# A change to a kernel

A Trainium2 kernel in Tile. Each change is traced through the code before it is run; then its result is given, and at the end why.

## The inputs

From the reference program:

~~~python
kernel_name = 'mk_macaron_d2_jaxref_r8_4e11c7'
~~~

The reference program's inputs, by name, type and shape:

~~~text
L0_attn_hidden_states: float32 [1, 1024, 512]
L0_attn_w_qkv: float32 [768, 512]
L0_attn_b_qkv: float32 [768]
L0_attn_w_dense: float32 [512, 512]
L0_attn_b_dense: float32 [512]
L0_ffn_gate_w: float32 [16, 512]
L0_ffn_bias: float32 [16]
L0_ffn_Wg: float32 [16, 256, 512]
L0_ffn_Wu: float32 [16, 256, 512]
L0_ffn_Wd: float32 [16, 512, 256]
L0_ffn_Sg: float32 [256, 512]
L0_ffn_Su: float32 [256, 512]
L0_ffn_Sd: float32 [512, 256]
L1_attn_Wqkv: float32 [512, 384]
L1_attn_bqkv: float32 [384]
L1_attn_Wo: float32 [128, 512]
L1_attn_bo: float32 [512]
L1_ffn_up: float32 [16, 32, 128]
L1_ffn_down: float32 [16, 128, 32]
L1_ffn_perm: int32 [512]
~~~

## The kernel

This version passes the check below. Parts that the changes do not touch are left out, as marked.

~~~python
from contextlib import ExitStack, contextmanager, nullcontext
import concourse.bass as bass
import concourse.tile as tile
from concourse import mybir
from concourse.masks import make_identity
from concourse._compat import with_exitstack
F32 = mybir.dt.float32
F32R = mybir.dt.float32r
BF16 = mybir.dt.bfloat16
F16 = mybir.dt.float16
I32 = mybir.dt.int32
AF = mybir.ActivationFunctionType
ALU = mybir.AluOpType
AX = mybir.AxisListType
PSUM = bass.MemoryType.PSUM
DRAM = bass.MemoryType.DRAM
P = 128
NT = 8
S = NT * P
H = 512
KC = H // P
E = 16
I = 256
TOPK = 4
EPS = 1e-5
NEG = -3.0e38
SLOTS = 47
SW = 48
XW = H + E
# ... lines 30 to 53 left out
):
    nc = tc.nc
    const = ctx.enter_context(tc.tile_pool(name="const", bufs=1))
    small = ctx.enter_context(tc.tile_pool(name="small", bufs=4))
    xnp = ctx.enter_context(tc.tile_pool(name="xn", bufs=2))
    dram = ctx.enter_context(tc.tile_pool(name="dram", bufs=1, space=DRAM))
    psum = {}
    @contextmanager
    def psum_pools(**bufs):
        with ExitStack() as st:
            for tag, (banks, n) in bufs.items():
                pool = st.enter_context(tc.tile_pool(name="ps" + tag, bufs=n, space=PSUM))
                psum[tag] = (pool, banks)
            yield
    def ptile(tag):
        pool, banks = psum[tag]
        shape = [P, 512] if banks == 1 else [P, banks, 512]
        return pool.tile(shape, F32, tag=tag, name="p" + tag)
    def tile_a():
        return ptile("A")
    def tile_b():
        return ptile("B")
    def tile_c():
        return ptile("C")
    def split(hi, lo, src):
        nc.scalar.copy(hi, src)
        nc.vector.tensor_tensor(lo, src, hi.bitcast(F32), ALU.subtract)
    def product(out, terms):
        n = len(terms)
        for i, (ah, al, bh, bl) in enumerate(terms):
            nc.tensor.matmul(out, lhsT=ah, rhs=bh, start=(i == 0), stop=False)
            nc.tensor.matmul(out, lhsT=ah, rhs=bl, start=False, stop=False)
            nc.tensor.matmul(out, lhsT=al, rhs=bh, start=False, stop=(i == n - 1))
    x_sb = const.tile([P, NT, H], F32, name="x_sb")
# ... lines 88 to 91 left out
    ident = const.tile([P, P], F32, name="ident")
    make_identity(nc, ident)
    mhalf = const.tile([P, 1], F32, name="mhalf")
    nc.gpsimd.memset(mhalf, -0.5)
    wg_sb = const.tile([P, KC, E], F32, name="wg_sb")
    nc.scalar.dma_start(out=wg_sb, in_=w_gate)
    wg_h = const.tile([P, KC, E], F32R, name="wg_h")
    wg_l = const.tile([P, KC, E], F32R, name="wg_l")
    split(wg_h, wg_l, wg_sb)
    bg_sb = const.tile([P, E], F32, name="bg_sb")
    nc.scalar.dma_start(out=bg_sb, in_=b_gate.partition_broadcast(P))
    before = const.tile([P, P], BF16, name="before")
# ... lines 104 to 108 left out
    ones = const.tile([P, P], BF16, name="ones")
    nc.gpsimd.memset(ones, 1.0)
    def counter(name, n, dtype, base=0, channel=0, step=1):
        ti = small.tile([P, n], I32, tag=name + "_i", name=name + "_i", bufs=1)
        nc.gpsimd.iota(ti, pattern=[[step, n]], base=base, channel_multiplier=channel)
        tf = const.tile([P, n], dtype, name=name)
        nc.vector.tensor_copy(tf, ti)
        return tf
# ... lines 117 to 123 left out
    x_rows = dram.tile([S + P, XW], F32, name="x_rows")
    y_rows = dram.tile([S + P, H], F32, name="y_rows")
    zero = const.tile([P, XW], F32, name="zero")
    nc.gpsimd.memset(zero, 0.0)
    nc.scalar.dma_start(out=x_rows[S : S + P, :], in_=zero)
    cmask = const.tile([P, P], BF16, name="cmask")
# ... lines 130 to 134 left out
    ident_b = const.tile([P, P], BF16, name="ident_b")
    ident_r = const.tile([P, P], F32R, name="ident_r")
# ... lines 137 to 139 left out
    early = early_stack.enter_context(tc.tile_pool(name="early", bufs=1))
    wqkv_h = early.tile([P, KC, 768], F32R, name="wqkv_h")
    wqkv_l = early.tile([P, KC, 768], F32R, name="wqkv_l")
    bqkv_sb = early.tile([P, 768], F32, name="bqkv_sb")
    wd_h = early.tile([P, KC, H], F32R, name="wd_h")
    wd_l = early.tile([P, KC, H], F32R, name="wd_l")
    bd_sb = early.tile([P, H], F32, name="bd_sb")
    cos_sb = early.tile([P, NT, 16], F32, name="cos_sb")
    sin_sb = early.tile([P, NT, 16], F32, name="sin_sb")
    def load_early(pool):
        for c in range(KC):
            for src, hi, lo in ((w_qkv, wqkv_h, wqkv_l), (w_dense, wd_h, wd_l)):
                n = src.shape[-1]
                raw = pool.tile([P, 768], F32, tag="raw", name="raw")
                nc.sync.dma_start(out=raw[:, :n], in_=src[:, c, :])
                split(hi[:, c, :], lo[:, c, :], raw[:, :n])
        nc.sync.dma_start(out=bqkv_sb, in_=b_qkv.partition_broadcast(P))
        nc.sync.dma_start(out=cos_sb, in_=cos_t)
        nc.sync.dma_start(out=sin_sb, in_=sin_t)
        nc.sync.dma_start(out=bd_sb, in_=b_dense.partition_broadcast(P))
    late = {}
    def load_late(pool):
        def new(name, shape, dtype=F32):
            late[name] = pool.tile(shape, dtype, name=name)
            return late[name]
        up_sb = new("up", [P, 4, 4, P])
        nc.gpsimd.memset(up_sb, 0.0)
        for j in range(4):
            rows = bass.ts(j, 32)
            nc.sync.dma_start(out=up_sb[rows, j], in_=up[rows])
        nc.sync.dma_start(out=new("down", [P, 16, 32]), in_=down)
        nc.sync.dma_start(out=new("w1", [P, KC, 384]), in_=w_qkv1)
        nc.sync.dma_start(out=new("bqk1", [P, 2]), in_=b_qk1)
        nc.sync.dma_start(out=new("bv1", [P, P]), in_=b_v1.partition_broadcast(P))
        nc.sync.dma_start(out=new("wo1", [P, H]), in_=w_o1)
        nc.sync.dma_start(out=new("bo1", [P, H]), in_=b_o1.partition_broadcast(P))
        pm = new("pm", [P, KC, H], F32R)
        pmt = new("pmt", [P, KC, H], F32R)
        with tc.tile_pool(name="perm", bufs=1) as pp:
            prow_i = pp.tile([P, H], I32, name="prow_i")
            pcol_i = pp.tile([P, KC], I32, name="pcol_i")
            nc.sync.dma_start(out=prow_i, in_=perm_row.partition_broadcast(P))
            nc.sync.dma_start(out=pcol_i, in_=perm_col)
            irow_i = pp.tile([P, H], I32, name="irow_i")
            icol_i = pp.tile([P, KC], I32, name="icol_i")
            nc.gpsimd.iota(irow_i, pattern=[[1, H]], base=0, channel_multiplier=0)
            nc.gpsimd.iota(icol_i, pattern=[[P, KC]], base=0, channel_multiplier=1)
            prow = pp.tile([P, H], F32, name="prow")
            pcol = pp.tile([P, KC], F32, name="pcol")
            irow = pp.tile([P, H], F32, name="irow")
            icol = pp.tile([P, KC], F32, name="icol")
            for dst, src in ((prow, prow_i), (pcol, pcol_i), (irow, irow_i), (icol, icol_i)):
                nc.vector.tensor_copy(dst, src)
            for c in range(KC):
                nc.vector.tensor_scalar(
                    pm[:, c, :], prow, icol[:, c : c + 1], None, ALU.is_equal
                )
                nc.vector.tensor_scalar(
                    pmt[:, c, :], irow, pcol[:, c : c + 1], None, ALU.is_equal
                )
    def layernorm_t(t, hi, lo, rows=None):
        st = small.tile([P, 6], F32, tag="st", name="st")
        mv = small.tile([P, 2], F32, tag="mv", name="mv")
        rstd = small.tile([P, 1], F32, tag="rstd", name="rstd")
        nc.vector.bn_stats(st, x_sb[:, t, :])
        nc.vector.bn_aggr(mv, st)
        nc.vector.tensor_scalar_add(rstd, mv[:, 1:2], EPS)
        nc.gpsimd.tensor_tensor(rstd, rstd, mhalf, ALU.pow)
        xn = xnp.tile([P, H], F32, tag="xn", name="xn")
        nc.vector.tensor_scalar(
            xn, x_sb[:, t, :], mv[:, 0:1], rstd, ALU.subtract, ALU.mult
        )
        if rows is not None:
            nc.sync.dma_start(out=rows[bass.ts(t, P), 0:H], in_=xn)
        ps = tile_c()
        for c in range(KC):
            nc.tensor.transpose(ps[:, bass.ts(c, P)], xn[:, bass.ts(c, P)], ident)
        split(hi, lo, ps.rearrange("p (c q) -> p c q", c=KC))
    def layernorm_all(pool, rows=None):
        xh = pool.tile([P, KC, S], F32R, name="xh")
        xl = pool.tile([P, KC, S], F32R, name="xl")
        for t in range(NT):
            tok = bass.ts(t, P)
            layernorm_t(t, xh[:, :, tok], xl[:, :, tok], rows)
        return xh, xl
    def ffn0(load_more):
        with ExitStack() as st:
            fp = st.enter_context(tc.tile_pool(name="f0", bufs=2))
            gp = st.enter_context(tc.tile_pool(name="f0g", bufs=1))
            st.enter_context(psum_pools(G=(1, 2), C=(1, 2), R=(1, 2), Y=(1, 2)))
            raw_gu = [gp.tile([P, 2048], F32, name=f"raw_gu{i}") for i in range(2)]
            raw_d = [gp.tile([P, 1024], F32, name=f"raw_d{i}") for i in range(2)]
            nc.sync.dma_start(out=raw_gu[1], in_=w_exp[E, :, 0:2048])
            nc.sync.dma_start(out=raw_d[1], in_=w_exp[E, :, 2048:3072])
            def split_gu(raw):
                wh = fp.tile([P, KC, 512], F32R, tag="wh", name="wh")
                wl = fp.tile([P, KC, 512], F32R, tag="wl", name="wl")
                for c in range(KC):
                    split(wh[:, c, :], wl[:, c, :], raw[:, bass.ts(c, 512)])
                return wh, wl
            xh, xl = layernorm_all(gp, x_rows)
            for t in range(NT):
                nc.scalar.dma_start(out=y_rows[bass.ts(t, P), :], in_=zero[:, 0:H])
# ... lines 243 to 245 left out
            rp = rs.enter_context(tc.tile_pool(name="f0r", bufs=1))
            scT = rp.tile([E, S], F32, name="scT")
            for n in range(2):
                ps = ptile("R")
                tok = bass.ts(n, 512)
                product(
                    ps[0:E, :],
                    [(wg_h[:, c, :], wg_l[:, c, :], xh[:, c, tok], xl[:, c, tok]) for c in range(KC)],
                )
                nc.scalar.activation(scT[:, tok], ps[0:E, :], AF.Sigmoid)
            ps = ptile("R")
            for t in range(NT):
                nc.tensor.transpose(
                    ps[:, bass.ts(t, E)], scT[:, bass.ts(t, P)], ident[0:E, 0:E]
                )
            full = [P, NT, E]
            sc = rp.tile(full, F32, name="sc")
# ... lines 263 to 266 left out
            def running(v, n, tag):
                k = 1
                while k < n:
                    w = rp.tile(list(v.shape), F32, tag=f"{tag}{k}", name=f"{tag}{k}")
                    nc.vector.tensor_copy(w[..., 0:k], v[..., 0:k])
                    nc.vector.tensor_tensor(w[..., k:n], v[..., k:n], v[..., 0 : n - k], ALU.add)
                    v = w
                    k *= 2
                return v
            top = rp.tile([P, NT, 8], F32, name="top")
# ... lines 277 to 279 left out
            above = rp.tile(full, F32, name="above")
            equal = rp.tile(full, F32, name="equal")
            nc.vector.tensor_tensor(above, sc, fourth, ALU.is_gt)
            nc.vector.tensor_tensor(equal, sc, fourth, ALU.is_equal)
            room = rp.tile([P, NT], F32, name="room")
# ... lines 285 to 290 left out
            chosen = rp.tile([P, NT + 1, E], BF16, name="chosen")
# ... lines 292 to 304 left out
            cw = rp.tile(full, F32, name="cw")
            den = rp.tile([P, NT], F32, name="den")
# ... lines 307 to 316 left out
            cnt_i = rp.tile([P, E], I32, name="cnt_i")
            n_slots = rp.tile([P, E], F32, name="n_slots")
# ... lines 319 to 322 left out
            first = rp.tile([P, E], F32, name="first")
            nc.vector.tensor_sub(first, upto, n_slots)
            last = rp.tile([P, 1], F32, name="last")
            slot = rp.tile([P, SW], F32, name="slot")
            nc.vector.tensor_scalar_add(last, upto[:, E - 1 : E], -1.0)
            nc.vector.tensor_scalar(slot, slot_row, last, None, ALU.min)
            past = rp.tile([P, SW, E], F32, name="past")
            expert = rp.tile([P, SW], F32, name="expert")
# ... lines 331 to 335 left out
            expert_i = gp.tile([1, SW], I32, name="expert_i")
            nc.vector.tensor_copy(expert_i, expert[0:1, :])
            fresh = gp.tile([1, SW], I32, name="fresh")
# ... lines 339 to 342 left out
            pos = rp.tile(full, F32, name="pos")
# ... lines 344 to 349 left out
            pick = rp.tile([P, NT, TOPK, E], F32, name="pick")
# ... lines 351 to 355 left out
            row = rp.tile([P, NT, TOPK], F32, name="row")
            nc.vector.tensor_reduce(row, pick, AX.X, ALU.add)
            row_i = rp.tile([P, NT, TOPK], I32, name="row_i")
            part_i = rp.tile([P, NT, TOPK], I32, name="part_i")
            lo = rp.tile([P, NT, TOPK], F32, name="lo")
            hi = rp.tile([P, NT, TOPK], F32, name="hi")
            val = rp.tile([P, NT, TOPK], F32, name="val")
# ... lines 363 to 371 left out
            for t in range(NT):
                for k in range(TOPK):
                    at = rp.tile([P, P], F16, tag="at", name="at", bufs=4)
                    of = rp.tile([P, SW], F16, tag="of", name="of", bufs=4)
# ... lines 376 to 384 left out
            token = gp.tile([P, SW], I32, name="token")
            nc.vector.tensor_scalar(token, pt[:, 0:SW], pad_col, None, ALU.add)
            is_expert = gp.tile([P, SW, E], F32, name="is_expert")
# ... lines 388 to 392 left out
            sp = st.enter_context(tc.tile_pool(name="f0s", bufs=2))
            issued = {}
            def load(s, ring, lo, n, regs):
                issued[s] = nc.sync.dma_start(
                    out=ring[s % 2],
                    in_=w_exp[bass.ds(regs[0], 1), :, bass.ds(lo, n)].rearrange("o p f -> (o p) f"),
                    cond=(regs[1] > 0),
                )
            def load_gu(s):
                with tc.issue_after(issued[s - 2].ins) if s >= 2 else nullcontext():
                    e = nc.sync.value_load(expert_i[0:1, s : s + 1], min_val=0, max_val=E - 1)
                    f = nc.sync.value_load(fresh[0:1, s : s + 1], min_val=0, max_val=1)
                load(s, raw_gu, 0, 2048, (e, f))
                return e, f
            def load_d(s, e, f):
                load(s, raw_d, 2048, 1024, (e, f))
            def gather(s):
                g = sp.tile([P, XW], F32, tag="g", name="g", bufs=4)
                nc.gpsimd.indirect_dma_start(
                    g, None, x_rows[:, :],
                    bass.IndirectOffsetOnAxis(ap=token[:, s : s + 1], axis=0),
                )
                return g
            def transposed(g, s):
                ps = ptile("C")
                for c in range(KC):
                    nc.tensor.transpose(ps[:, bass.ts(c, P)], g[:, bass.ts(c, P)], ident)
                gh = sp.tile([P, KC, P], F32R, tag="gh", name="gh")
                gl = sp.tile([P, KC, P], F32R, tag="gl", name="gl")
                split(gh, gl, ps.rearrange("p (c q) -> p c q", c=KC))
                junk = sp.tile([P, E], F32, tag="junk", name="junk")
                w = sp.tile([P, 1], F32, tag="w", name="w", bufs=4)
# ... lines 425 to 428 left out
            def gate_up(lh, ll, wts):
                pg = ptile("G")
                product(pg, [(lh[:, c, :], ll[:, c, :], wts[0][:, c, :], wts[1][:, c, :]) for c in range(KC)])
                sg = fp.tile([P, I], F32, tag="sg", name="sg")
                nc.scalar.activation(sg, pg[:, 0:I], AF.Silu)
                z = fp.tile([P, I], F32, tag="z", name="z")
                nc.vector.tensor_mul(z, sg, pg[:, I : 2 * I])
                return z
            def project(z, wd):
# ... lines 438 to 440 left out
                zT = fp.tile([P, I], F32, tag="zT", name="zT")
                nc.scalar.copy(zT, pz[:, 0:I])
                def finish():
                    py = ptile("Y")
                    for ic in range(2):
                        nc.tensor.matmul(
                            py, lhsT=zT[:, bass.ts(ic, P)], rhs=wd[:, bass.ts(ic, 512)],
                            start=(ic == 0), stop=(ic == 1),
                        )
                    return py
                return finish
            def add_shared(py, t):
                nc.vector.scalar_tensor_tensor(
                    x_sb[:, t, :], py, 0.5, x_sb[:, t, :], ALU.mult, ALU.add
                )
            def add_slot(py, s, w):
                y = sp.tile([P, H], F32, tag="y", name="y", bufs=3)
                nc.scalar.activation(y, py, AF.Copy, scale=w)
                nc.gpsimd.indirect_dma_start(
                    y_rows[:, :], bass.IndirectOffsetOnAxis(ap=token[:, s : s + 1], axis=0),
                    y, None, compute_op=ALU.add,
                )
# ... lines 463 to 465 left out
            def rows_of(j):
                if j < n_jobs and jobs[j][0] == "s":
                    gs[j] = gather(jobs[j][1])
            def prepare(j):
                if j >= n_jobs:
                    return
                kind, i = jobs[j]
                if kind == "t":
                    xs[j] = (xh[:, :, bass.ts(i, P)], xl[:, :, bass.ts(i, P)], None, w_shared)
                else:
                    xs[j] = (*transposed(gs.pop(j), i), split_gu(raw_gu[i % 2]))
                    if i + 2 < SLOTS:
                        regs[i + 2] = load_gu(i + 2)
# ... lines 479 to 482 left out
            rows_of(NT + 1)
            prepare(0)
            for j in range(n_jobs + 2):
                rows_of(j + 3)
                if j < n_jobs:
                    lh, ll, w, wts = xs[j]
                    zs[j] = gate_up(lh, ll, wts)
                prepare(j + 1)
                if 1 <= j <= n_jobs:
                    kind, i = jobs[j - 1]
                    fin[j - 1] = project(zs.pop(j - 1), raw_d[1] if kind == "t" else raw_d[i % 2])
                if j >= 2:
                    kind, i = jobs[j - 2]
                    py = fin.pop(j - 2)()
                    if kind == "t":
                        add_shared(py, i)
                        if i == NT - 1:
                            load_d(1, *regs[1])
                    else:
                        add_slot(py, i, xs[j - 2][2])
                        if i + 2 < SLOTS:
# ... lines 504 to 506 left out
            for t in range(NT):
                g = sp.tile([P, H], F32, tag="y", name="back", bufs=3)
                nc.sync.dma_start(out=g, in_=y_rows[bass.ts(t, P), :])
                nc.vector.tensor_add(x_sb[:, t, :], x_sb[:, t, :], g)
    def attention0():
        with tc.tile_pool(name="a0", bufs=1) as ap1, tc.tile_pool(
            name="a0w", bufs=2
        ) as ap2, tc.tile_pool(name="a0p", bufs=8) as ap3, psum_pools(
            M=(1, 2), A=(1, 3), B=(1, 1), C=(1, 2)
        ):
            kz = ap1.tile([P, 2, 4, S], F32R, name="kz")
            nc.gpsimd.memset(kz.bitcast(F32), 0.0)
            va = ap1.tile([P, NT, 8, 32], F32, name="va")
            nc.gpsimd.memset(va, 1.0)
            augs = []
            for i in range(3):
                aug = ap1.tile([P, 40, 64], F32R, name=f"aug{i}")
                nc.gpsimd.memset(aug[:, :, 48:64].bitcast(F32), 0.0)
                nc.gpsimd.memset(aug[:, 32:40, 48:50].bitcast(F32), 1.0)
                augs.append(aug)
            def prepare(t):
                state = {}
                aug = augs[t % 3]
                tok = bass.ts(t, P)
                def ln():
                    xh = ap2.tile([P, KC, P], F32R, tag="xh", name="xh", bufs=1)
                    xl = ap2.tile([P, KC, P], F32R, tag="xl", name="xl", bufs=1)
                    state["x"] = xh, xl
                    layernorm_t(t, xh, xl)
                    nc.gpsimd.tensor_add(x_sb[:, t, :], x_sb[:, t, :], bd_sb)
                    nc.gpsimd.memset(aug[:, 0:32, 48:50].bitcast(F32), 0.0)
                def qkv(dst, lo, n):
                    cols = bass.ds(lo, n)
                    xh, xl = state["x"]
                    product(dst[:, :n], [
                        (xh[:, c, :], xl[:, c, :], wqkv_h[:, c, cols], wqkv_l[:, c, cols])
                        for c in range(KC)
                    ])
                def project_q():
                    qk = ap2.tile([P, 40, 16], F32, tag="qk", name="qk", bufs=1)
                    state["qk"] = qk
                    qkf = qk.rearrange("p g d -> p (g d)")
                    pq = tile_c()
                    qkv(pq, 0, 512)
                    nc.vector.tensor_add(qkf[:, 0:512], pq, bqkv_sb[:, 0:512])
                def project_kv():
                    qk = state["qk"]
                    qkf = qk.rearrange("p g d -> p (g d)")
                    pk = tile_c()
                    qkv(pk, 512, 256)
                    nc.vector.tensor_add(qkf[:, 512:640], pk[:, 0:128], bqkv_sb[:, 512:640])
                    nc.vector.tensor_add(
                        va[:, t, :, 0:16],
                        pk[:, 128:256].rearrange("p (g d) -> p g d", d=16),
                        bqkv_sb[:, 640:768].rearrange("p (g d) -> p g d", d=16),
                    )
                def rotate():
                    qk = state["qk"]
                    rot = ap2.tile([P, 40, 16], F32, tag="rot", name="rot", bufs=1)
                    half = [P, 40, 8]
                    cos = cos_sb[:, t, :].unsqueeze(1).to_broadcast([P, 40, 16])
                    sin_a = sin_sb[:, t, 0:8].unsqueeze(1).to_broadcast(half)
                    sin_b = sin_sb[:, t, 8:16].unsqueeze(1).to_broadcast(half)
                    nc.vector.tensor_mul(rot[:, :, 0:8], qk[:, :, 8:16], sin_a)
                    nc.vector.tensor_mul(rot[:, :, 8:16], qk[:, :, 0:8], sin_b)
                    nc.vector.tensor_mul(qk, qk, cos)
                    nc.vector.tensor_add(qk, qk, rot)
                    nc.scalar.copy(aug[:, :, 0:16], qk)
                    hi = aug[:, :, 0:16].bitcast(F32)
                    nc.scalar.copy(aug[:, 0:32, 16:32], hi[:, 0:32])
                    nc.scalar.copy(aug[:, 32:40, 32:48], hi[:, 32:40])
                    nc.vector.tensor_sub(aug[:, 0:32, 32:48], qk[:, 0:32], hi[:, 0:32])
                    nc.vector.tensor_sub(aug[:, 32:40, 16:32], qk[:, 32:40], hi[:, 32:40])
                def keys():
                    pt = turned([aug[:, 32 + 2 * i : 34 + 2 * i, :] for i in range(4)])
                    for j in range(2):
                        rows = bass.ts(j, 64)
                        nc.any.tensor_copy(
                            kz[rows, j, :, tok],
                            pt[rows, :].rearrange("p (i q) -> p i q", i=4),
                        )
                return [ln, project_q, project_kv, rotate, keys]
            def turned(blocks):
                pt = tile_c().bitcast(F32R)
                for i, b in enumerate(blocks):
                    nc.tensor.transpose(pt[:, bass.ts(i, P)], b.rearrange("p j d -> p (j d)"), ident_r)
                return pt
            def queries(aug, qt, i):
                pt = turned([aug[:, 8 * i + 2 * r : 8 * i + 2 * r + 2, :] for r in range(4)])
                nc.scalar.copy(qt[:, i, :], pt)
            def maxima(t):
                state = {}
                aug = augs[t % 3]
                n_keys = (t + 1) * P
                n_ch = 1 if n_keys <= 512 else 2
                nm = ap2.tile([P, 2, 32], F32, tag="nm", name="nm")
                def unit(i, r, j):
                    for ch in range(n_ch):
                        n = min(512, n_keys - ch * 512)
                        diag = ch == n_ch - 1
                        pa = ptile("M")
                        nc.tensor.matmul(
                            pa[:, :n],
                            lhsT=state["qt"][:, i, bass.ts(r, P)],
                            rhs=kz[:, j, i, bass.ds(ch * 512, n)],
                            start=True,
                            stop=not diag,
                        )
                        if diag:
                            nc.tensor.matmul(
                                pa[:, n - P : n], lhsT=ident_b, rhs=cmask, start=False, stop=True
                            )
                        h = 8 * i + 2 * r + j
                        nc.vector.tensor_reduce(
                            nm[:, ch, h : h + 1], pa[:, :n], AX.X, ALU.max, negate=True
                        )
                def last():
                    if n_ch == 2:
                        nc.vector.tensor_tensor(nm[:, 0, :], nm[:, 0, :], nm[:, 1, :], ALU.min)
                    m = nm[:, 0, :].unsqueeze(2)
                    nc.vector.tensor_copy(aug[:, 0:32, 48:49], m)
                    nc.vector.tensor_sub(
                        aug[:, 0:32, 49:50], m, aug[:, 0:32, 48:49].bitcast(F32)
                    )
                def begin(i):
                    if i == 0:
                        state["qt"] = ap2.tile([P, 4, 512], F32R, tag="qt1", name="qt1", bufs=1)
                    queries(aug, state["qt"], i)
                units = []
                for i in range(4):
                    units.append(lambda i=i: begin(i))
                    units += [lambda i=i, r=r, j=j: unit(i, r, j) for r in range(4) for j in range(2)]
                return [*units, last]
            def attend(t):
                state = {}
                aug = augs[t % 3]
                cn = ap2.tile([P, 2, 4, 4, 16], F32, tag="cn", name="cn")
                def begin(i):
                    if i == 0:
                        state["qt"] = ap2.tile([P, 4, 512], F32R, tag="qt2", name="qt2")
                    queries(aug, state["qt"], i)
                def scores(s, kt, j4):
                    i, j = 2 * s + j4 // 2, j4 % 2
                    pa = tile_a()
                    nc.tensor.matmul(
                        pa, lhsT=kz[:, j, i, bass.ts(kt, P)], rhs=state["qt"][:, i, :],
                        start=True, stop=True,
                    )
                    pt = ap3.tile([P, 512], F32, tag="pt", name="pt")
                    nc.scalar.activation(pt, pa, AF.Exp, scale=1.0 / 16.0)
                    if kt == t:
                        v = pt.rearrange("p (r q) -> p r q", q=P)
                        nc.gpsimd.affine_select(
                            out=v, in_=v, pattern=[[0, 4], [1, P]], compare_op=ALU.is_ge,
                            fill=0.0, base=0, channel_multiplier=-1,
                        )
                    return pt
                def values(s, kt, pts):
                    for j in range(4):
                        nc.tensor.matmul(
                            state[s][bass.ts(j, 32), :],
                            lhsT=va[:, kt, 4 * s + j, :],
                            rhs=pts[j],
                            start=(kt == 0),
                            stop=(kt == t),
                        )
                def unit(s, kt):
                    if kt == 0:
                        state[s] = tile_b()
                    pts = [scores(s, kt, j) for j in range(4)]
                    if kt > 0:
                        values(s, kt - 1, state["pts"])
                    state["pts"] = pts
                def end(s):
                    values(s, t, state["pts"])
                    ct = ap2.tile([P, 512], F32, tag="ct", name="ct", bufs=1)
                    nc.scalar.copy(ct, state[s])
                    pt = tile_c()
                    for r in range(4):
                        nc.tensor.transpose(pt[:, bass.ts(r, P)], ct[:, bass.ts(r, P)], ident)
                    v = pt.rearrange("p (g d) -> p g d", d=32)
                    rs = small.tile([P, 16], F32, tag="rs", name="rs")
                    nc.vector.reciprocal(rs.unsqueeze(2), v[:, :, 16:17])
                    nc.vector.tensor_mul(
                        cn[:, s].rearrange("p r j d -> p (r j) d"),
                        v[:, :, 0:16],
                        rs.unsqueeze(2).to_broadcast([P, 16, 16]),
                    )
                def dense():
                    flat = cn.rearrange("p s r j d -> p (s r j d)")
                    pt = tile_c()
                    for c in range(KC):
                        nc.tensor.transpose(pt[:, bass.ts(c, P)], flat[:, bass.ts(c, P)], ident)
                    ch = ap2.tile([P, KC, P], F32R, tag="ch", name="ch", bufs=1)
                    cl = ap2.tile([P, KC, P], F32R, tag="cl", name="cl", bufs=1)
                    split(ch, cl, pt.rearrange("p (c q) -> p c q", c=KC))
                    po = tile_c()
                    product(po, [
                        (ch[:, c, :], cl[:, c, :], wd_h[:, c, :], wd_l[:, c, :]) for c in range(KC)
                    ])
                    nc.vector.tensor_add(x_sb[:, t, :], x_sb[:, t, :], po)
                units = [lambda i=i: begin(i) for i in range(4)]
                for s in range(2):
                    units += [
                        lambda s=s, kt=kt: unit(s, kt)
                        for kt in range(t + 1)
                    ]
                    units.append(lambda s=s: end(s))
                return [*units, dense]
            def interleave(a, b):
                done = 0
                for i, u in enumerate(a):
                    u()
                    upto = (i + 1) * len(b) // len(a)
                    for w in b[done:upto]:
                        w()
                    done = upto
            for u in [*prepare(0), *prepare(1), *maxima(0)]:
                u()
            for t in range(NT):
                work = attend(t)
                side = []
                if t + 1 < NT:
                    side += maxima(t + 1)
                if t + 2 < NT:
                    side += prepare(t + 2)
                interleave(work, side)
    def ffn1(final):
        ov = out.rearrange("(t p) h -> p t h", p=P)
        with tc.tile_pool(name="f1", bufs=2) as fp, tc.tile_pool(name="f1g", bufs=4) as gp, tc.tile_pool(name="f1x", bufs=1) as gx, psum_pools(A=(2, 2), B=(1, 2), C=(1, 2)):
            xh, xl = layernorm_all(gx)
            def permuted(n):
                xp = fp.tile([P, 4, 512], F32, tag="xp", name="xp")
                for i in range(4):
                    ps = tile_c()
                    for c in range(KC):
                        for part in (xh, xl):
                            nc.tensor.matmul(
                                ps,
                                lhsT=late["pm"][:, c, bass.ts(i, P)],
                                rhs=part[:, c, bass.ts(n, 512)],
                                start=(c == 0 and part is xh),
                                stop=(c == KC - 1 and part is xl),
                            )
                    nc.vector.tensor_copy(xp[:, i, :], ps)
                return xp
            def up_gelu(xp, i):
                gs = []
                for pair in range(2):
                    pa = tile_a()
                    for jj in range(2):
                        nc.tensor.matmul(
                            pa[:, jj, :], lhsT=late["up"][:, pair * 2 + jj, i, :], rhs=xp[:, i, :],
                            start=True, stop=True,
                        )
                    g = gp.tile([P, 2, 512], F32, tag="g", name="g")
                    nc.scalar.activation(g, pa, AF.Gelu)
                    gs.append(g)
                return gs
            def down_t(gs, i, yT):
                pb = tile_b()
                for j in range(4):
                    nc.tensor.matmul(
                        pb[bass.ts(j, 32), :],
                        lhsT=late["down"][:, i * 4 + j, :],
                        rhs=gs[j // 2][:, j % 2, :],
                        start=True,
                        stop=True,
                    )
                split(yT[0][:, i, :], yT[1][:, i, :], pb)
            def unpermuted(yT, n):
                for tt in range(4):
# ... lines 779 to 791 left out
            xps = [permuted(0), permuted(1)]
            waiting = None
            for n in range(2):
                yT = [
                    fp.tile([P, 4, 512], F32R, tag=f"yT{part}", name=f"yT{part}")
                    for part in range(2)
                ]
                for i in range(4):
                    gs = up_gelu(xps[n], i)
                    if waiting is not None:
                        down_t(*waiting)
                        if i == 0:
# ... lines 804 to 807 left out
    def attention1():
        scale = 1.0 / float(P) ** 0.5
        with tc.tile_pool(name="a1", bufs=1) as ap1, tc.tile_pool(name="a1w", bufs=2) as ap2, psum_pools(A=(2, 2), B=(1, 2), C=(1, 2)):
            qkT = ap1.tile([P, 2, S], F32, name="qkT")
            v = ap1.tile([P, NT, P], F32, name="v")
            w1_h = ap1.tile([P, KC, 384], F32R, name="w1_h")
            w1_l = ap1.tile([P, KC, 384], F32R, name="w1_l")
            split(w1_h, w1_l, late["w1"])
            rs = ap1.tile([P, NT], F32, name="rs")
# ... lines 817 to 843 left out
            def probabilities(t):
# ... lines 845 to 850 left out
                nm = small.tile([P, 1], F32, tag="nm1", name="nm1")
                nc.vector.tensor_reduce(nm, pa, AX.XY, ALU.max, negate=True)
                nc.vector.tensor_scalar_mul(nm, nm, scale)
                pr = ap2.tile([P, 2, 512], F32, tag="pr", name="pr")
                sm = small.tile([P, 1], F32, tag="sm1", name="sm1")
# ... lines 856 to 858 left out
            def transposed(pr, pT, tt):
                for n in range(2):
                    ps = tile_c()
                    for k in range(4):
                        nc.tensor.transpose(ps[:, bass.ts(k, P)], pr[:, n, bass.ts(k, P)], ident)
                    nc.any.tensor_copy(
                        pT[:, n * 4 : n * 4 + 4, bass.ts(tt, P)],
                        ps.rearrange("p (k q) -> p k q", k=4),
                    )
            def project(pT, n):
# ... lines 869 to 874 left out
                oT = ap2.tile([P, 512], F32, tag="oT", name="oT")
# ... lines 876 to 884 left out
            for n in range(2):
                pT = ap2.tile([P, NT, 512], F32, tag="pT", name="pT")
# ... lines 887 to 895 left out
    late_pool = ctx.enter_context(tc.tile_pool(name="late", bufs=1))
# ... lines 897 to 900 left out
def kernel(**inputs):
# ... lines 902 to 905 left out
    def chunks(w):
        return w.reshape(-1, P, w.shape[-1]).transpose(1, 0, 2)
    def rows_last(w):
        wt = np.swapaxes(w, -1, -2)
        wt = wt.reshape(*wt.shape[:-2], -1, P, wt.shape[-1])
        wt = np.swapaxes(wt, -2, -3)
        return wt.reshape(*wt.shape[:-2], -1)
    def expert(gate, up, down):
        gu = [rows_last(a["L0_ffn_" + n]) for n in (gate, up)]
        gu = np.stack([w.reshape(*w.shape[:-1], KC, I) for w in gu], axis=-2)
        return np.concatenate([gu.reshape(*gu.shape[:-3], -1), rows_last(a["L0_ffn_" + down])], axis=-1)
    w_exp = np.concatenate([expert("Wg", "Wu", "Wd"), expert("Sg", "Su", "Sd")[None]])
    def by_head(w):
        w = w.reshape(4, 2, 6, 16, -1)
        q = w[:, :, 0:4].transpose(0, 2, 1, 3, 4).reshape(512, -1)
        return np.concatenate([q, w[:, :, 4].reshape(128, -1), w[:, :, 5].reshape(128, -1)])
# ... lines 922 to 950 left out
    args = [
        nc.dram_tensor(k, v.shape, mybir.dt.from_np(v.dtype), kind="ExternalInput").ap()
        for k, v in arrays.items()
    ]
    args.append(nc.dram_tensor("out_0_dram", (S, H), F32, kind="ExternalOutput").ap())
# ... lines 956 to 960 left out
~~~

## The check

Each version is built for the chip and then run in the instruction-level simulator with its race detector on. The run must end, and the outputs must be finite and agree with the reference within bounds. A version can fail by a data race, a semaphore race, a deadlock, NaN or inf, wrong values, a read of memory that it has not written, or a refusal by the build. The simulator fills memory that was never written with NaN and refuses most reads of bytes that still belong to an earlier tile. Tile gives a tile its slot at its first write; tiles of one tag take their slots in the order in which the code first writes them, while other ready work may be reordered; a deadlock over slots is found when the kernel is built.

## Change 1, to the kernel above

~~~diff
--- before.py
+++ after.py
@@ -197,7 +197,7 @@
                 nc.vector.tensor_scalar(
                     pmt[:, c, :], irow, pcol[:, c : c + 1], None, ALU.is_equal
                 )
-    def layernorm_t(t, hi, lo, rows=None):
+    def layernorm(t):
         st = small.tile([P, 6], F32, tag="st", name="st")
         mv = small.tile([P, 2], F32, tag="mv", name="mv")
         rstd = small.tile([P, 1], F32, tag="rstd", name="rstd")
@@ -209,8 +209,8 @@
         nc.vector.tensor_scalar(
             xn, x_sb[:, t, :], mv[:, 0:1], rstd, ALU.subtract, ALU.mult
         )
-        if rows is not None:
-            nc.sync.dma_start(out=rows[bass.ts(t, P), 0:H], in_=xn)
+        return xn
+    def transpose_split(xn, hi, lo):
         ps = tile_c()
         for c in range(KC):
             nc.tensor.transpose(ps[:, bass.ts(c, P)], xn[:, bass.ts(c, P)], ident)
@@ -220,7 +220,10 @@
         xl = pool.tile([P, KC, S], F32R, name="xl")
         for t in range(NT):
             tok = bass.ts(t, P)
-            layernorm_t(t, xh[:, :, tok], xl[:, :, tok], rows)
+            xn = layernorm(t)
+            if rows is not None:
+                nc.sync.dma_start(out=rows[tok, 0:H], in_=xn)
+            transpose_split(xn, xh[:, :, tok], xl[:, :, tok])
         return xh, xl
     def ffn0(load_more):
         with ExitStack() as st:
@@ -512,8 +515,8 @@
         with tc.tile_pool(name="a0", bufs=1) as ap1, tc.tile_pool(
             name="a0w", bufs=2
         ) as ap2, tc.tile_pool(name="a0p", bufs=8) as ap3, psum_pools(
-            M=(1, 2), A=(1, 3), B=(1, 1), C=(1, 2)
-        ):
+            M=(1, 3), A=(1, 3), B=(1, 1), C=(1, 1)
+        ), tc.manual_schedule():
             kz = ap1.tile([P, 2, 4, S], F32R, name="kz")
             nc.gpsimd.memset(kz.bitcast(F32), 0.0)
             va = ap1.tile([P, NT, 8, 32], F32, name="va")
@@ -528,13 +531,15 @@
                 state = {}
                 aug = augs[t % 3]
                 tok = bass.ts(t, P)
-                def ln():
+                def norm():
+                    state["xn"] = layernorm(t)
+                    nc.gpsimd.tensor_add(x_sb[:, t, :], x_sb[:, t, :], bd_sb)
+                    nc.gpsimd.memset(aug[:, 0:32, 48:50].bitcast(F32), 0.0)
+                def turn():
                     xh = ap2.tile([P, KC, P], F32R, tag="xh", name="xh", bufs=1)
                     xl = ap2.tile([P, KC, P], F32R, tag="xl", name="xl", bufs=1)
                     state["x"] = xh, xl
-                    layernorm_t(t, xh, xl)
-                    nc.gpsimd.tensor_add(x_sb[:, t, :], x_sb[:, t, :], bd_sb)
-                    nc.gpsimd.memset(aug[:, 0:32, 48:50].bitcast(F32), 0.0)
+                    transpose_split(state["xn"], xh, xl)
                 def qkv(dst, lo, n):
                     cols = bass.ds(lo, n)
                     xh, xl = state["x"]
@@ -572,6 +577,8 @@
                     nc.vector.tensor_mul(qk, qk, cos)
                     nc.vector.tensor_add(qk, qk, rot)
                     nc.scalar.copy(aug[:, :, 0:16], qk)
+                def parts():
+                    qk = state["qk"]
                     hi = aug[:, :, 0:16].bitcast(F32)
                     nc.scalar.copy(aug[:, 0:32, 16:32], hi[:, 0:32])
                     nc.scalar.copy(aug[:, 32:40, 32:48], hi[:, 32:40])
@@ -581,11 +588,14 @@
                     pt = turned([aug[:, 32 + 2 * i : 34 + 2 * i, :] for i in range(4)])
                     for j in range(2):
                         rows = bass.ts(j, 64)
-                        nc.any.tensor_copy(
+                        nc.scalar.copy(
                             kz[rows, j, :, tok],
                             pt[rows, :].rearrange("p (i q) -> p i q", i=4),
                         )
-                return [ln, project_q, project_kv, rotate, keys]
+                return [
+                    (0.3, norm), (0.5, turn), (2.6, project_q), (1.3, project_kv),
+                    (1.0, rotate), (1.0, parts), (0.5, keys),
+                ]
             def turned(blocks):
                 pt = tile_c().bitcast(F32R)
                 for i, b in enumerate(blocks):
@@ -600,26 +610,29 @@
                 n_keys = (t + 1) * P
                 n_ch = 1 if n_keys <= 512 else 2
                 nm = ap2.tile([P, 2, 32], F32, tag="nm", name="nm")
-                def unit(i, r, j):
-                    for ch in range(n_ch):
-                        n = min(512, n_keys - ch * 512)
-                        diag = ch == n_ch - 1
-                        pa = ptile("M")
+                def begin(i):
+                    if i == 0:
+                        state["qt"] = ap2.tile([P, 4, 512], F32R, tag="qt1", name="qt1", bufs=1)
+                    queries(aug, state["qt"], i)
+                def unit(i, r, j, ch):
+                    n = min(512, n_keys - ch * 512)
+                    diag = ch == n_ch - 1
+                    pa = ptile("M")
+                    nc.tensor.matmul(
+                        pa[:, :n],
+                        lhsT=state["qt"][:, i, bass.ts(r, P)],
+                        rhs=kz[:, j, i, bass.ds(ch * 512, n)],
+                        start=True,
+                        stop=not diag,
+                    )
+                    if diag:
                         nc.tensor.matmul(
-                            pa[:, :n],
-                            lhsT=state["qt"][:, i, bass.ts(r, P)],
-                            rhs=kz[:, j, i, bass.ds(ch * 512, n)],
-                            start=True,
-                            stop=not diag,
+                            pa[:, n - P : n], lhsT=ident_b, rhs=cmask, start=False, stop=True
                         )
-                        if diag:
-                            nc.tensor.matmul(
-                                pa[:, n - P : n], lhsT=ident_b, rhs=cmask, start=False, stop=True
-                            )
-                        h = 8 * i + 2 * r + j
-                        nc.vector.tensor_reduce(
-                            nm[:, ch, h : h + 1], pa[:, :n], AX.X, ALU.max, negate=True
-                        )
+                    h = 8 * i + 2 * r + j
+                    nc.vector.tensor_reduce(
+                        nm[:, ch, h : h + 1], pa[:, :n], AX.X, ALU.max, negate=True
+                    )
                 def last():
                     if n_ch == 2:
                         nc.vector.tensor_tensor(nm[:, 0, :], nm[:, 0, :], nm[:, 1, :], ALU.min)
@@ -628,15 +641,20 @@
                     nc.vector.tensor_sub(
                         aug[:, 0:32, 49:50], m, aug[:, 0:32, 48:49].bitcast(F32)
                     )
-                def begin(i):
-                    if i == 0:
-                        state["qt"] = ap2.tile([P, 4, 512], F32R, tag="qt1", name="qt1", bufs=1)
-                    queries(aug, state["qt"], i)
                 units = []
                 for i in range(4):
-                    units.append(lambda i=i: begin(i))
-                    units += [lambda i=i, r=r, j=j: unit(i, r, j) for r in range(4) for j in range(2)]
-                return [*units, last]
+                    units.append((0.5, lambda i=i: begin(i)))
+                    for r in range(4):
+                        for j in range(2):
+                            for ch in range(n_ch):
+                                n = min(512, n_keys - ch * 512)
+                                units.append((
+                                    0.07 + n / 960.0, lambda i=i, r=r, j=j, ch=ch: unit(i, r, j, ch)
+                                ))
+                for i in range(3):
+                    at = 1 + (i + 1) * (1 + 8 * n_ch) - 1
+                    units.insert(at - 4, units.pop(at))
+                return [*units, (0.3, last)]
             def attend(t):
                 state = {}
                 aug = augs[t % 3]
@@ -660,27 +678,23 @@
                             out=v, in_=v, pattern=[[0, 4], [1, P]], compare_op=ALU.is_ge,
                             fill=0.0, base=0, channel_multiplier=-1,
                         )
-                    return pt
-                def values(s, kt, pts):
+                    state[s, kt, j4] = pt
+                def values(s, kt):
+                    if kt == 0:
+                        state[s] = tile_b()
                     for j in range(4):
                         nc.tensor.matmul(
                             state[s][bass.ts(j, 32), :],
                             lhsT=va[:, kt, 4 * s + j, :],
-                            rhs=pts[j],
+                            rhs=state.pop((s, kt, j)),
                             start=(kt == 0),
                             stop=(kt == t),
                         )
-                def unit(s, kt):
-                    if kt == 0:
-                        state[s] = tile_b()
-                    pts = [scores(s, kt, j) for j in range(4)]
-                    if kt > 0:
-                        values(s, kt - 1, state["pts"])
-                    state["pts"] = pts
-                def end(s):
-                    values(s, t, state["pts"])
-                    ct = ap2.tile([P, 512], F32, tag="ct", name="ct", bufs=1)
-                    nc.scalar.copy(ct, state[s])
+                def leave(s):
+                    state["ct", s] = ap2.tile([P, 512], F32, tag="ct", name="ct", bufs=1)
+                    nc.scalar.copy(state["ct", s], state[s])
+                def turn(s):
+                    ct = state["ct", s]
                     pt = tile_c()
                     for r in range(4):
                         nc.tensor.transpose(pt[:, bass.ts(r, P)], ct[:, bass.ts(r, P)], ident)
@@ -692,45 +706,65 @@
                         v[:, :, 0:16],
                         rs.unsqueeze(2).to_broadcast([P, 16, 16]),
                     )
-                def dense():
+                def turn_all():
                     flat = cn.rearrange("p s r j d -> p (s r j d)")
-                    pt = tile_c()
-                    for c in range(KC):
-                        nc.tensor.transpose(pt[:, bass.ts(c, P)], flat[:, bass.ts(c, P)], ident)
                     ch = ap2.tile([P, KC, P], F32R, tag="ch", name="ch", bufs=1)
                     cl = ap2.tile([P, KC, P], F32R, tag="cl", name="cl", bufs=1)
-                    split(ch, cl, pt.rearrange("p (c q) -> p c q", c=KC))
+                    state["c"] = ch, cl
+                    transpose_split(flat, ch, cl)
+                def dense():
+                    ch, cl = state["c"]
                     po = tile_c()
                     product(po, [
                         (ch[:, c, :], cl[:, c, :], wd_h[:, c, :], wd_l[:, c, :]) for c in range(KC)
                     ])
                     nc.vector.tensor_add(x_sb[:, t, :], x_sb[:, t, :], po)
-                units = [lambda i=i: begin(i) for i in range(4)]
-                for s in range(2):
-                    units += [
-                        lambda s=s, kt=kt: unit(s, kt)
-                        for kt in range(t + 1)
-                    ]
-                    units.append(lambda s=s: end(s))
-                return [*units, dense]
-            def interleave(a, b):
-                done = 0
-                for i, u in enumerate(a):
+                steps = [(s, kt) for s in range(2) for kt in range(t + 1)]
+                units = [(0.5, lambda: begin(0)), (0.5, lambda: begin(1))]
+                for n, (s, kt) in enumerate(steps):
+                    before_ = steps[n - 1] if n else None
+                    for j in range(4):
+                        units.append((0.5, lambda s=s, kt=kt, j=j: scores(s, kt, j)))
+                        if j == 1 and before_:
+                            units.append((0.9, lambda b=before_: values(*b)))
+                            if before_ == (0, t):
+                                units.append((0.1, lambda: leave(0)))
+                    if n == 0:
+                        units += [(0.5, lambda: begin(2)), (0.5, lambda: begin(3))]
+                    if n == t + 2 or (t == 0 and n == 1):
+                        units.append((0.7, lambda: turn(0)))
+                tail = [
+                    (0.9, lambda: values(1, t)), (0.1, lambda: leave(1)), (0.7, lambda: turn(1)),
+                    (0.5, turn_all), (2.6, dense),
+                ]
+                return units, tail
+            def spread(a, b):
+                both = []
+                for w in (a, b):
+                    total, done = sum(c for c, _ in w), 0.0
+                    for c, u in w:
+                        both.append(((done + c / 2) / total, len(both), c, u))
+                        done += c
+                return [(c, u) for _, _, c, u in sorted(both, key=lambda x: x[:2])]
+            def run(units):
+                for _, u in units:
                     u()
-                    upto = (i + 1) * len(b) // len(a)
-                    for w in b[done:upto]:
-                        w()
-                    done = upto
-            for u in [*prepare(0), *prepare(1), *maxima(0)]:
-                u()
+            run([*prepare(0), *prepare(1), *maxima(0)])
+            tail = []
             for t in range(NT):
-                work = attend(t)
+                body, nxt = attend(t)
                 side = []
                 if t + 1 < NT:
-                    side += maxima(t + 1)
+                    side = maxima(t + 1)
                 if t + 2 < NT:
-                    side += prepare(t + 2)
-                interleave(work, side)
+                    side = spread(side, prepare(t + 2))
+                body = [*body[:4], *spread(body[4:], tail)]
+                if side:
+                    head, side = side[:4], side[4:]
+                    run(head)
+                run(spread(body, side))
+                tail = nxt
+            run(tail)
     def ffn1(final):
         ov = out.rearrange("(t p) h -> p t h", p=P)
         with tc.tile_pool(name="f1", bufs=2) as fp, tc.tile_pool(name="f1g", bufs=4) as gp, tc.tile_pool(name="f1x", bufs=1) as gx, psum_pools(A=(2, 2), B=(1, 2), C=(1, 2)):
~~~

### Trace

1. The hunks, in order.
   - `layernorm_t` becomes `layernorm(t)`, which returns `xn`, and `transpose_split(xn, hi, lo)`. The `rows` store moves to `layernorm_all`.
   - attention0 pools become M 3, A 3, B 1, C 1, and `tc.manual_schedule()` is entered.
   - `prepare` is cut into norm, turn, project_q, project_kv, rotate, parts and keys, each with a cost. `keys` copies on ScalarE.
   - `maxima` gets one unit per `ch`, and three `begin` units move four places earlier.
   - `attend` gains `leave`, `turn`, `turn_all` and a `tail`. Tag "B" is taken in `values` at `kt == 0`, and `pt` tiles live in `state[s, kt, j4]`.
   - `interleave` becomes `spread`, a merge on cost midpoints. The tail of tile t runs among the body of t+1.

2. Does PSUM still fit? 3+3+1+1 = 8 banks of 2 KiB, the same 8 as 2+3+1+2. It fits exactly.

3. Does the layernorm split keep its data? `layernorm_all` stores `rows[tok, 0:H]` with `tok = bass.ts(t, P)`, the same bytes as before. In `prepare`, `state["xn"]` is set by `norm` and read by `turn`, later in the same list. `spread` keeps the order within each list, because midpoints rise. "xn" has 2 slots and one prepare is open at a time. `bd_sb` is still added after the statistics read `x_sb[:, t, :]`. This closes.

4. Are the new operands legal? `nc.scalar.copy(kz[rows, j, :, tok], pt[rows, :]...)` reads PSUM and writes SBUF, with 64 partitions starting at 0 or 64. ScalarE can do both. `turn_all` passes `flat` as [P, 512], which `transpose_split` slices in 128s, as it does `xn`. These are legal.

5. Do the moved `begin` units of `maxima` hit the right index? Each i block has 1 + 8*n_ch units, so begin(i+1) sits at (i+1)*(1+8*n_ch), which is `at`. For n_ch = 1: 9, 18, 27, going to 5, 14, 23. Each pop and insert leaves later indices alone. `qt1` is taken at i = 0 and slices i are disjoint, and since each begin only moves earlier, each unit still follows its own begin.

6. Can one slot for C block? turn, project_q, project_kv, keys, queries, `turn(s)`, transpose_split and dense each take one C tile, and finish reading it before their unit returns. No unit keeps a C tile while another asks for one, so C is handed on in code order.

7. Aug rotation: prepare(t+2) writes slot (t+2)%3 = (t-1)%3. The queries of attend(t-1) are in its body, not its tail, so they are traced earlier. Nothing is overwritten too soon. For `ct` (one slot), turn(0) at n = t+2 precedes the tail's leave(1), and the tail's turn(1), at 1.35/4.8 = 0.281, precedes the next leave(0) near the middle of the body.

8. Now tag "B", one slot. A new B tile is first written by values(0,0) of tile t. The old one, state[1] of t-1, is last written by values(1,t-1) and read by `leave(1)`, both in the tail. Does the merge put these two before values(0,0)? The tail costs are 0.9, 0.1, 0.7, 0.5, 2.6, total 4.8. Midpoints: values 0.45/4.8 = 0.0938, leave 0.95/4.8 = 0.1979.

9. The body side: `body[:4]` is begin(0), begin(1) and two scores. `body[4:]` starts with two scores, begin(2), begin(3) (2.0 together), then two scores (3.0), then values(0,0) of cost 0.9, with midpoint 3.45. Its total is 2.0 + 2.9*(2t+1) + 0.1 + 0.7.
   - t = 1: 11.5, so 0.300. Leave comes first.
   - t = 2: 17.3, so 0.1994. Leave at 0.1979 still comes first, narrowly.
   - t = 3: 23.1, so 0.1494. values(0,0) now comes before leave(1).
   - t = 6: 40.5, so 0.0852. It comes even before values(1,5) at 0.0938.
   - t = 7: 46.3, so 0.0745, the same.

   The second merge, with `side`, keeps this order.

10. Does t = 3 merely delay? PE's values(0,0) needs the B slot, which is released after ScalarE's `nc.scalar.copy(state["ct", s], state[s])`. Between them in the code stands scores(0,1,2), midpoint 4.15/23.1 = 0.180. Its matmul is behind values(0,0) on PE, and its Exp is ahead of leave(1) on ScalarE. In code order ScalarE waits for PE's scores, PE waits for the B slot, and the slot waits for ScalarE. That is a cycle even if only each engine's order is fixed. The Trainium skill's PSUM page has ScalarE as strict FIFO and matmuls in program order, so neither queue can step past the blocked entry.

11. At t = 6 PE alone suffices: values(0,0) waits for a slot whose holder still needs values(1,5), later on PE. Before this change the scheduler could move ready work forward. `tc.manual_schedule()` by its name gives that up and takes the traced order. Its body is not printed, so this is the one assumption.

12. The eight `pt` slots: before values(1,t-1) runs, four old tiles and four new are live. At t = 3 scores(0,1,0) has midpoint 2.25/23.1 = 0.097, after 0.0938, so it fits. At t = 4 it is 2.25/28.9 = 0.078, asking for a ninth tile too early. Under a strict global order that is a second blockage, later than t = 3.

13. Weighing: values and indices agree everywhere traced, and no unwritten read appears. The finding is the B slot: from t = 3 on, the merge puts its next first write before its last reader. With the order taken from the code, the build should find a slot deadlock at t = 3. Only a scheduler that still reorders would escape it.

Verdict before the run: it deadlocks (chance of passing: 17 in 100).

### Result

The version deadlocked.

~~~text
DeadlockException: Deadlock detected!
Tile pB_6093 (needed by I-6094, InstMatmult from kernel.py::686) is waiting for a slot of tag 'B' of pool 'psB' (bufs=1); all of that tag's slots are held by pB_5832.
If the tiles on a line above must be live at the same time, raise bufs= for their tag or give some of them another tag.
  line 990, in kernel: with tile.TileContext(nc) as tc:
~~~

## Trying a fix

Steps 8 to 10 found this: pB_6093 in tag B, bufs=1, needs the slot held by pB_5832 before its last use is traced. It is enough that values(1,t-1) and leave(1) precede values(0,0) for every t. Placing them after `body[:4]` ensures that and cures step 12's pt shortage.

~~~diff
--- before.py
+++ after.py
@@ -759,5 +759,5 @@
                 if t + 2 < NT:
                     side = spread(side, prepare(t + 2))
-                body = [*body[:4], *spread(body[4:], tail)]
+                body = [*body[:4], *tail[:2], *spread(body[4:], tail[2:])]
                 if side:
                     head, side = side[:4], side[4:]
~~~

Both uses of the old B tile now precede the next first write, whatever t is. At most six pt tiles are live. The remaining tail costs 3.8, so turn(1) has midpoint 0.35/3.8 = 0.092 and still precedes leave(0), which keeps ct at one tile. PSUM stays at eight banks, and an empty tail slices safely. The remaining risk is a fault hidden behind the build failure, perhaps in left-out lines; a pass is likely. Chance of passing: 88 in 100.

The patched version passed the check.

The run confirms that the build gets past tag "B" and that the check passes; the patched version was not run on a chip. The patch cures the fault. It gives up spreading `values(1, t)` and `leave(1)` of the old tile over the next body; the other three tail units are still merged. The run did not count live `pt` tiles, so the figure of six rests on the code.

## Why change 1 failed

The rule is that a tile's first write waits until a slot of its tag is free, so the last use of the tile that holds the slot must not itself wait on that write. With the work kept in traced order, tracing the old tile's last use first ensures this. A later last use closes a cycle when it is queued behind the write or depends on work that is, as steps 10 and 11 show. Here the tag is `B=(1, 1)`, so each new tile needs the slot of the one just before it.

Before the change `end(s)` did the values and the copy in one unit, ahead of the next `tile_b()`, and there was no `manual_schedule()`.

On a chip. The build stops while the instructions are being ordered, so no program exists and nothing reaches a chip.

The trace in hindsight. Steps 8 to 10 decided the case, and their midpoints hold on a recount. Step 11 guessed from its name that `tc.manual_schedule()` keeps the traced order; the result supports this, though the message does not name the tile index.

Step 12's second suspicion, a ninth `pt` tile at t = 4, was stated only for a strict global order and was not reached, since the build stopped on B. The patched version does not have it: `values(1,t-1)` is traced after only two new scores, so the old four tiles are read in time.

To carry over. When a change merges two work lists by computed position under a manual schedule, compute, for each tag of n slots and every trip, whether fewer than n older tiles still have their last use ahead at the new tile's first write. Where it does not, look for a path by which that use waits on the new write. Ratios that hold on short trips can flip on longer ones.
